# A change to a kernel

A Trainium2 kernel in raw Bass. Each change is traced through the code before it is run; then its result is given, and at the end why.

## The inputs

From the reference program:

~~~python
kernel_name = 'mk_prb_d2_jaxref_r8_f9c1cd'
~~~

The reference program's inputs, by name, type and shape:

~~~text
L0_attn_x: float32 [32, 256, 128]
L0_attn_Wq: float32 [128, 128]
L0_attn_bq: float32 [128]
L0_attn_Wdown: float32 [128, 32]
L0_attn_bdown: float32 [32]
L0_attn_Wup: float32 [32, 256]
L0_attn_bup: float32 [256]
L0_attn_Wout: float32 [128, 128]
L0_attn_bout: float32 [128]
L0_ffn_W_gate: float32 [128, 8]
L0_ffn_W_in: float32 [8, 128, 512]
L0_ffn_b_in: float32 [8, 512]
L0_ffn_W_out: float32 [8, 512, 128]
L0_ffn_b_out: float32 [8, 128]
L1_attn_W_in: float32 [128, 384]
L1_attn_b_in: float32 [384]
L1_attn_k0: float32 [1, 128, 128]
L1_attn_k1: float32 [1, 128, 128]
L1_attn_gamma: float32 [128]
L1_attn_beta: float32 [128]
L1_attn_W_out: float32 [128, 128]
L1_attn_b_out: float32 [128]
L1_ffn_gate_w: float32 [8, 128]
L1_ffn_w1: float32 [8, 128, 512]
L1_ffn_b1: float32 [8, 512]
L1_ffn_w2: float32 [8, 512, 128]
L1_ffn_b2: float32 [8, 128]
~~~

## The kernel

This version passes the check below. Parts that the changes do not touch are left out, as marked.

~~~python
import concourse.bass as bass
from concourse import mybir
from contextlib import ExitStack
P = 128
BATCH, TIME, D = 32, 256, 128
BLKS = TIME // P
NT = BATCH * BLKS
H, DH = 16, 8
LAT = 32
E, HID = 8, 512
MK = HID // P
FT = 256
# ... lines 13 to 15 left out
DR = D + 2
# ... lines 17 to 20 left out
SCALE = float(DH) ** -0.5
EPS = 1e-5
BIG = 3.0e38
C_ID, C_TRI, C_R8, C_THR, C_IOTA = 0, P, 2 * P, 2 * P + E, 2 * P + E + NT * P // FT
C_END = C_IOTA + NFL + 2
NTHR = NT * P // FT
W_Q, W_G0, W_O0, W_IN1, W_G1, W_O1, W_GAM, W_BET, W_END = 0, 128, 136, 264, 648, 656, 784, 785, 786
R_END = 1024
B_QKV, B_O0, B_IN1, B_O1, B_END = 0, 3 * D, 4 * D, 7 * D, 8 * D
WCAT = HID + MK * D + MK
NPAIR = NT // 2
NG = NT // 4
OWN = 11
T_FIRST = 10
QKV_APART = T_FIRST + 2
def tiles_of(b):
# ... lines 37 to 43 stand in the diff
    fp32, bf16, i32, u32 = mybir.dt.float32, mybir.dt.bfloat16, mybir.dt.int32, mybir.dt.uint32
    ALU, ACT, AX = mybir.AluOpType, mybir.ActivationFunctionType, mybir.AxisListType
    ds = bass.ds
    ctx = ExitStack()
    with ctx:
        def sb(name, shape, dt=fp32):
            return ctx.enter_context(nc.sbuf_tensor(name, shape, dt))
        def sem(name):
            return ctx.enter_context(nc.semaphore(name))
        def dram(name, shape, dt=fp32):
            return nc.dram_tensor(name, shape, dt, kind="Internal").ap()
        sorted_x = [dram(f"sorted_x{n}", (NFILL * FILL * P, DR)) for n in range(2)]
        y_d = [dram(f"y_tok{n}", (2 * TOKS + FILL * P, D)) for n in range(2)]
        xt_d = dram("xt_d", (NG, P, 4 * P))
        bo3_d = [dram(f"bo3_{n}", (3, E * D), bf16) for n in range(2)]
        b3_d = dram("b3_d", (3, B_END), bf16)
        res_d = dram("res_d", (P, NT * D))
        X = sb("X", [P, NT, D])
        XN = sb("XN", [P, NT, DR])
        BG = sb("BG", [P, 16384])
        FF = sb("FF", [P, 8736])
# ... lines 65 to 74 left out
        xg = sb("xg", [P, 2, 4 * P])
# ... lines 76 to 79 left out
        rstd = sb("rstd", [P, 2, NT])
        shift = sb("shift", [P, 2, NT])
# ... lines 82 to 105 left out
        OT = BG[:, 15456:15712]
        Y0 = BG[:, 0:8192].rearrange("p (s c n) -> p s c n", s=4, c=8)
        xT0 = BG[:, 0:4096].rearrange("p (s n) -> p s n", s=8)
        biasf = BG[0:E, 8192:8576]
        biasr = BG[0:E, 8576:8960]
        bias3 = BG[0:E, 8960:9536].bitcast(bf16).rearrange("p (i n) -> p i n", i=3)
        kvf = BG[0:1, 9536:9792]
        kvr = BG[0:1, 9792:10048]
        kv3 = BG[0:1, 10048:10432].bitcast(bf16).rearrange("p (i n) -> p i n", i=3)
        inf = BG[0:1, 10432:10816]
        inr = BG[0:1, 10816:11200]
        in3 = BG[0:1, 11200:11776].bitcast(bf16).rearrange("p (i n) -> p i n", i=3)
        V = BG[:, 0:8192]
        X1 = BG[:, 8192:16384]
        R = X1.rearrange("p (j d) -> p j d", d=D)
        X2 = X[:, :, :].rearrange("p j d -> p (j d)")
# ... lines 122 to 133 stand in the diff
        pat = TPB[:, 3072:3072 + FILL * DR]
        rts = [[a[:, i * 512:(i + 1) * 512].rearrange("p (j e) -> p j e", e=E) for i in range(7)] for a in (FF, TPB)]
        rcmps = [a[:, 3072:3072 + NFL * E] for a in (FF, TPB)]
        patr = pat.rearrange("p (r d) -> p r d", r=FILL)
        tp = [a.rearrange("p (c n) -> p c n", c=8) for a in (TPB[:, 0:2048], TPB[:, 2048:4096], FF[:, 5664:7712])]
        ps = [ctx.enter_context(nc.psum_tensor(f"ps{i}", [P, 512], fp32)) for i in range(8)]
        psH = ps[0:4]
        psT, psY, psQ, psA = ps[4:8]
        psC = [psQ, psA]
        psS = [psH[2], psH[3]]
        psO = [psH[2], psH[3], psQ, psA]
        psV = [psT, psY, psH[0], psH[1]]
        psP = psA
        s_x = [sem(f"x_loaded{i}") for i in range(4)]
        s_cst = sem("weights_loaded")
        s_w3 = sem("kv_weights_loaded")
# ... lines 150 to 170 left out
        s_shift = sem("shift_ready")
        s_tr = sem("xn_transposed")
        s_xt = sem("xT_ready")
        s_gate = sem("gate_logits")
        s_xtst = [sem(f"xT_stored{i}") for i in range(8)]
        s_ex = sem("gate_exp")
        s_rin = sem("route_exp_in")
        s_tot = sem("route_totals")
        s_rank = sem("route_counts_in")
        s_rows = sem("row_indices_ready")
        s_route = sem("routed")
        s_sc = sem("rows_scattered")
        s_w = [sem(f"expert_tile_loaded{i}") for i in range(4)]
        s_xs = [sem(f"rows_loaded{i}") for i in range(4)]
        s_XT = sem("rows_transposed")
        s_xsT = sem("xsT_ready")
        s_H = sem("hidden_psum")
        s_gelu = sem("hidden_ready")
        s_Y = sem("expert_out_psum")
        s_yev = sem("expert_out_ready")
        s_ysc = [sem(f"expert_out_scattered{i}") for i in range(4)]
        s_yl = [sem(f"token_outputs_loaded{i}") for i in range(4)]
        s_xp = [sem(f"xp_loaded{i}") for i in range(4)]
        s_qps = sem("qkv_psum")
        s_qkv = sem("qkv_ready")
        s_pp = sem("pool_product_halves")
        s_own = sem("vector_products_ready")
        s_S = sem("scores_psum")
        s_sub = sem("scores_ready")
        s_exp = sem("probs_ready")
        s_pv = sem("values_weighted")
        s_on = sem("heads_ready")
        s_ot = sem("heads_transposed")
        s_otsb = sem("headsT_ready")
# ... lines 205 to 213 stand in the diff
        s_pev = sem("projection_ready")
        s_gps = sem("second_gate_psum")
        s_gev = sem("second_gate_ready")
        s_tp = [sem(f"toeplitz_loaded{i}") for i in range(3)]
        s_cmm = sem("conv_psum")
        s_cev = sem("conv_ready")
        s_cg = sem("conv_gathered")
        s_ctr = sem("conv_transposed")
        s_cT = sem("convT_ready")
        s_ops = sem("conv_out_psum")
        s_oev = sem("conv_out_added")
        s_out = sem("out_stored")
        block = ctx.enter_context(nc.Block())
        x_v = x.rearrange("b (k p) d -> p k b d", p=P)
        out_v = out.rearrange("b (k p) d -> p k b d", p=P)
        sx_v = [t[0:NF * FT, :].rearrange("(f p r) d -> f p (r d)", p=P, r=FR) for t in sorted_x]
        fill_v = [t.rearrange("(c p r) d -> c p (r d)", p=P, r=FILL) for t in sorted_x]
# ... lines 231 to 236 stand in the diff
            if n > 0:
                eng.wait_ge(s, n)
        def qk_product(eng, b, t, h0=0, n=H):
            q = qkv[:, b % 4, t, h0 * DH:(h0 + n) * DH].rearrange("p (h e) -> p h e", h=n)
            k = qkv[:, b % 4, t, D:2 * D].rearrange("p (g e) -> p g e", g=H)
            o = t * 2048 + h0 * D
            return eng.tensor_tensor(
                prod[:, b % 2, o:o + n * D].rearrange("p (h g e) -> p h g e", h=n, g=H),
                q[:, :, None, :].to_broadcast([P, n, H, DH]), k[:, None, :, :].to_broadcast([P, n, H, DH]), ALU.mult)
        @block.sync
        def _(sp):
            for c in range(4):
                k, b0 = c // 2, (c % 2) * 16
                sp.dma_start(X[:, c * 16:(c + 1) * 16, :], x_v[:, k, b0:b0 + 16, :]).then_inc(s_x[c], 16)
            xt_pairs = xt_d.rearrange("g p (h n) -> g h p n", h=2)
            def fill(layer, c):
                sp.dma_start(fill_v[layer][c, :, :], pat).then_inc(s_zf[layer], 16)
            def load_xp(m):
                wait(sp, s_qps, 2 * (m - 4) + 2)
                sp.dma_start(xp[:, m % 4, :], xt_pairs[m // 2, m % 2, :, :]).then_inc(s_xp[m % 4], 16)
            sp.wait_ge(s_pat, 1)
            for c in range(NFILL - NG):
                fill(0, c)
            for g in range(NG):
                sp.wait_ge(s_xt, g + 1)
                sp.dma_start(xt_d[g, :, :], xT0[:, g % 8, :]).then_inc(s_xtst[g % 8], 16)
                fill(0, NFILL - NG + g)
                if g == 1:
                    for s in range(2):
                        sp.wait_ge(s_xtst[s], 16)
                    for m in range(4):
                        load_xp(m)
            for s in range(8):
                sp.wait_ge(s_xtst[s], 16 * (NG // 8))
            def load_rows(layer, f):
                G = layer * NF + f
                sp.dma_start(xs[:, G % 4, :, :].rearrange("p r n -> p (r n)"), sx_v[layer][f, :, :])\
                    .then_inc(s_xs[G % 4], 16)
            def load_weights(layer, f):
                G = layer * NF + f
                e = sp.value_load(eid[0:1, f:f + 1], min_val=0, max_val=E - 1)
                sp.dma_start(wc[:, G % 4, :], moe[layer][ds(e, 1), :, :].rearrange("a p n -> p (a n)"))\
                    .then_inc(s_w[G % 4], 16)
                sp.dma_start(bo[0:3, G % 4, :], bo3_d[layer][:, ds(e * D, D)]).then_inc(s_w[G % 4], 16)
            def first_tiles(layer):
                sp.wait_ge(s_route, layer + 1)
                for f in range(4):
                    load_weights(layer, f)
                sp.wait_ge(s_sc, 16 * 2 * NT * (layer + 1))
                for f in range(4):
                    load_rows(layer, f)
            def tile_ahead(layer, f):
                sp.wait_ge(s_yev, layer * NF + f - 3)
                load_rows(layer, f)
                load_weights(layer, f)
            def store_out(i):
                sp.wait_ge(s_oev, 2 * i + 2)
                sp.wait_ge(s_comb, 8 + i + 1)
                k, b0 = i // 4, (i % 4) * 8
                sp.dma_start(out_v[:, k, b0:b0 + 8, :], R[:, 8 * i:8 * i + 8, :]).then_inc(s_out, 16)
            def load_outputs(layer):
                for s in range(4):
# ... lines 299 to 310 stand in the diff
            sp.wait_ge(s_bo3st, 32)
            for m in range(4, T_FIRST + 4):
                load_xp(m)
                for c in range(2 * (m - 4), min(2 * (m - 4) + 2, NFILL)):
                    fill(1, c)
            first_tiles(0)
            for b in range(T_FIRST, LAST_STEP + 1):
                if b + 4 < NPAIR:
                    load_xp(b + 4)
                for f in tiles_of(b):
                    if f + 4 < NF:
                        tile_ahead(0, f + 4)
            load_outputs(0)
            for i in range(8):
                sp.wait_ge(s_comb, i + 1)
                sp.dma_start(res_d[:, i * 1024:(i + 1) * 1024], X2[:, i * 1024:(i + 1) * 1024]).then_inc(s_resst, 16)
            def conv_matrices(cv):
                for n in range(D // 8):
                    N = 16 * cv + n
                    wait(sp, s_cmm, N - 2)
                    if N == 2:
                        sp.wait_ge(s_gps, NG)
                    src = bass.AP(kpad[cv].tensor, n * (8 * 3 * TAPS) + cv, [[1, P], [3 * TAPS, 8], [1, 2 * P]])
                    sp.dma_start(tp[N % 3], src).then_inc(s_tp[N % 3], 16)
            sp.wait_ge(s_zf[1], 16 * NFILL)
            sp.wait_ge(s_route, 2)
            conv_matrices(0)
            conv_matrices(1)
            sp.wait_ge(s_cev, 16)
            first_tiles(1)
            for f in range(4, NF):
                if f == 8:
                    sp.wait_ge(s_resst, 16 * 8)
                if 8 <= f < 16:
                    i = f - 8
                    sp.dma_start(X1[:, i * 1024:(i + 1) * 1024], res_d[:, i * 1024:(i + 1) * 1024]).then_inc(s_resld, 16)
# ... lines 347 to 350 left out
            sp.wait_ge(s_out, 16 * 8)
            for n in range(2):
                sp.wait_ge(s_zf[n], 16 * NFILL)
        @block.gpsimd
        def _(pool):
            psteps = [0]
            def plink(ins):
                psteps[0] += 1
                ins.then_inc(s_pst, 1)
                pool.wait_ge(s_pst, psteps[0])
            plink(pool.memset(pat, 0.0))
# ... lines 362 to 364 left out
            def split(dst, src, left):
                plink(pool.tensor_copy(dst[:, 0, :], src))
                plink(pool.tensor_tensor(left, src, dst[:, 0, :], ALU.subtract))
                plink(pool.tensor_copy(dst[:, 1, :], left))
                plink(pool.tensor_tensor(left, left, dst[:, 1, :], ALU.subtract))
                plink(pool.tensor_copy(dst[:, 2, :], left))
# ... lines 371 to 388 left out
            pool.wait_ge(s_b3xst, 16)
            pool.dma_start(b3[0:3, B_IN1:B_O1], b3_d[:, B_IN1:B_O1]).then_inc(s_b3x, 16)
            def beside_tensor_engine(layer, n):
                if layer == 0:
                    if n >= 14 and n % 6 == 2:
                        b, half = divmod((n - 14) // 6, 2)
                        if half:
                            wait(pool, s_pv, b)
                        else:
                            pool.wait_ge(s_own, b + 2)
                elif n < 34:
                    if n >= 6 and n % 4 == 2:
                        pool.wait_ge(s_pps, min(14 + n // 2, NT // 2))
                elif n >= 40 and n % 6 == 4:
                    pool.wait_ge(s_cmm, min((n - 40) // 3 + 1, 2 * D // 8))
            def scatter(layer):
# ... lines 405 to 411 stand in the diff
                    plink(pool.tensor_copy(XN[:, :, D].bitcast(u32), tags[:, k, :]))
                    for j in range(NT):
                        beside_tensor_engine(layer, k * NT + j)
                        pool.indirect_dma_start(
                            sorted_x[layer], bass.IndirectOffsetOnAxis(ap=idx[:, k, j:j + 1], axis=0),
                            XN[:, j, :], None).then_inc(s_sc, 16)
            def scatter_outputs(layer, f):
                G = layer * NF + f
                pool.wait_ge(s_yev, G + 1)
                for r in range(FR):
                    pool.indirect_dma_start(
                        y_d[layer], bass.IndirectOffsetOnAxis(ap=yidx[:, G % 4, r:r + 1], axis=0),
                        ys[:, G % 4, r * D:(r + 1) * D], None).then_inc(s_ysc[G % 4], 16)
            scatter(0)
            for b in range(OWN - 1, LAST_STEP + 1):
                late = [f - 3 for f in tiles_of(b) if f >= 3]
                if b + 1 < NPAIR:
                    pool.wait_ge(s_qkv, 2 * (b + 1) + 2)
                    pool.wait_ge(s_sub, b + 1)
                    for t in range(2):
                        qk_product(pool, b + 1, t).then_inc(s_pp, 1)
                for f in late:
# ... lines 434 to 442 stand in the diff
            act.dma_start(rws, rows).then_inc(s_cst, 16)
            act.dma_start(biasf[:, 0:D], rows.rearrange("a (r d) -> (a r) d", d=D)).then_inc(s_bf, 16)
            act.dma_start(cst[:, :], consts).then_inc(s_cst, 16)
            act.dma_start(w1s[:, :], w128).then_inc(s_cst, 16)
            for layer in range(2):
                act.dma_start(biasf[:, (1 + layer) * D:(2 + layer) * D], bout_d[layer]).then_inc(s_bf, 16)
            def copy_xT(layer, g):
                G = layer * NG + g
                act.wait_ge(s_tr, G + 1)
                if layer == 0:
                    wait(act, s_gate, G - 7)
                    wait(act, s_xtst[g % 8], 16 * (g // 8))
                    act.copy(xT0[:, g % 8, :], psH[g % 2][:, :]).then_inc(s_xt, 1)
                else:
                    act.copy(HT[:, g, :], psH[g % 4][:, :]).then_inc(s_xt, 1)
            def std_dev(n, j0, j1, norms):
                act.wait_ge(s_var, n)
                act.activation(sdev[:, 0:norms, j0:j1], var[:, 0:norms, j0:j1], ACT.Sqrt).then_inc(s_rstd, 1)
            def rows_T(layer, f):
                G = layer * NF + f
                act.wait_ge(s_XT, G + 1)
                wait(act, s_H, 2 * (G - 2) + 2)
                act.copy(xsT[:, G % 2, :], psT[:, 0:FT]).then_inc(s_xsT, 1)
            def gelus(layer, f):
                G = layer * NF + f
                wait(act, s_Y, G - 1)
# ... lines 469 to 474 left out
            def expert_evac(layer, f):
                G = layer * NF + f
                act.wait_ge(s_Y, G + 1)
                wait(act, s_ysc[G % 4], 32 * (G // 4))
# ... lines 479 to 483 left out
            def evac_qkv(m, t):
                bank = qkv_bank(m, t)
                act.wait_ge(s_qps, 2 * m + t + 1)
                if t == 0:
                    wait(act, s_pv, m - 3)
                if m < OWN:
                    if t == 0:
                        wait(act, s_own, m - 1)
                    for dst, c in ((psH[m % 2][:, t * D:(t + 1) * D], 0), (qkv[:, m % 4, t, D:2 * D], D)):
                        act.copy(dst.rearrange("p (e h) -> p e h", e=DH),
# ... lines 494 to 497 left out
            def pair_heads(b):
                act.wait_ge(s_ot, b + 1)
                wait(act, s_ao, b)
                act.copy(OT, psQ[:, 0:256]).then_inc(s_otsb, 1)
            def pair_exp(b):
                act.wait_ge(s_sub, b + 1)
                wait(act, s_pv, b)
                act.activation(psP[:, :], S[:, b % 2, :], ACT.Exp, scale=SCALE).then_inc(s_exp, 1)
            std_dev(1, *FIRST[0], 1)
            std_dev(2, *FIRST[1], 1)
            for g in range(8):
                copy_xT(0, g)
            std_dev(3, *FIRST[2], 1)
            for g in range(8, 12):
                copy_xT(0, g)
            std_dev(4, *FIRST[3], 1)
            for g in range(12, NG):
                copy_xT(0, g)
# ... lines 516 to 523 left out
            for b in range(LAST_STEP + 1):
# ... lines 525 to 528 left out
                for c in range(max(len(tiles), 3)):
                    if c < len(tiles):
                        gelus(0, tiles[c])
                    if c == 0 and 3 <= b < NPAIR + 3:
                        pair_heads(b - 3)
                    if c == 2 and b + 2 < NPAIR:
                        evac_qkv(b + 2, 0)
                    if c == (1 if b < T_FIRST else 2) and b < NPAIR:
                        pair_exp(b)
                    if c < len(tiles) and tiles[c] > 0:
                        expert_evac(0, tiles[c] - 1)
                    if c < len(tiles) and tiles[c] + 2 < NF:
                        rows_T(0, tiles[c] + 2)
                    if c < len(tiles) and tiles[c] == NF - 1:
                        expert_evac(0, NF - 1)
                    if c == 2 and b + 2 < NPAIR:
# ... lines 545 to 567 stand in the diff
            act.wait_ge(s_xt, 2 * NG)
            reverse(0)
            reverse(1)
            act.wait_ge(s_rin, 2)
# ... lines 572 to 578 stand in the diff
            for u in range(NT // 2):
                act.wait_ge(s_pps, u + 1)
                act.copy(VX1j[:, 2 * u:2 * u + 2, :], psV[u % 4][:, :].rearrange("p (j n) -> p j n", j=2))\
                    .then_inc(s_pev, 1)
                if u % 2 == 1 and u // 2 + 2 < NG:
                    reverse(u // 2 + 2)
            rows_T(1, 0)
            rows_T(1, 1)
            for f in range(NF):
                gelus(1, f)
                if f > 0:
                    expert_evac(1, f - 1)
                if f + 2 < NF:
                    rows_T(1, f + 2)
            expert_evac(1, NF - 1)
            def out_T(g):
                act.wait_ge(s_ctr, g + 1)
                wait(act, s_ops, g - 1)
                act.copy(xT[:, g % 2, :], psH[g % 2][:, :]).then_inc(s_cT, 1)
            for g in range(NG):
                out_T(g)
        @block.tensor
        def _(pe):
# ... lines 602 to 618 left out
            def transposes_and_gates(layer, wg):
                if layer == 1:
                    pe.wait_ge(s_xup, NPAIR)
                    pe.wait_ge(s_qkv, 2 * NPAIR)
                    pe.wait_ge(s_gelu, NF)
                    pe.wait_ge(s_yev, NF)
                def gates(g):
                    pe.wait_ge(s_xt, NG * layer + g + 1)
                    if layer == 0 and g == 12:
                        pe.wait_ge(s_inf, 1)
                    for k in range(4):
                        j = 4 * g + k
                        bank, c0 = (psQ, j * E) if j < 48 else (psA, (j - 48) * E)
                        n = min(P, 512 - c0)
                        src = xT0[:, g % 8, :] if layer == 0 else HT[:, g, :]
                        t = pe.matmul(bank[:, c0:c0 + n], src[:, k * P:(k + 1) * P],
                                      w1s[:, wg:wg + n], start=True, stop=True)
                    t.then_inc(s_gate, 1)
                for g in range(NG):
                    if layer == 0:
                        bank = psH[g % 2]
                        pe.wait_ge(s_xn, g + 1)
# ... lines 641 to 647 stand in the diff
                        t = pe.transpose(bank[:, k * P:(k + 1) * P], src, ident)
                    t.then_inc(s_tr, 1)
                    if g > 0:
                        gates(g - 1)
                gates(NG - 1)
            def route_counts(layer):
                pe.wait_ge(s_rank, layer + 1)
                pe.matmul(psA[:, 0:E], tri, small[:, 0, :], start=True, stop=True)
                pe.matmul(psA[:, E:2 * E], ones[:, :], small[:, 0, :], start=True, stop=True).then_inc(s_tot, 1)
            def rows_X(layer, f):
                G = layer * NF + f
                pe.wait_ge(s_xs[G % 4], 16 * (G // 4 + 1))
                wait(pe, s_xsT, G)
                for r in range(FR):
                    t = pe.transpose(psT[:, r * P:(r + 1) * P], xs[:, G % 4, r, 0:D], ident)
                t.then_inc(s_XT, 1)
            def hidden(layer, f):
# ... lines 665 to 667 left out
                wait(pe, s_gelu, G - 1)
# ... lines 669 to 675 left out
            def expert_out(layer, f):
                G = layer * NF + f
                pe.wait_ge(s_gelu, G + 1)
                wait(pe, s_yev, G)
# ... lines 680 to 687 left out
            def heads_T(b):
                pe.wait_ge(s_on, b + 1)
                pe.wait_ge(s_qkv, 2 * min(b + 5, NPAIR))
                wait(pe, s_xup, b)
# ... lines 692 to 702 left out
            def sum_products(b):
                pe.wait_ge(s_own, b + 1)
                wait(pe, s_sub, b - 1)
# ... lines 706 to 710 left out
            def qkv_tile(m, t):
# ... lines 712 to 714 left out
                if m < QKV_APART:
                    wait(pe, s_qkv, 2 * m - 1 + t)
                else:
                    pe.wait_ge(s_qkv, 2 * m + t)
                    if t == 0:
                        wait(pe, s_xup, m - 4)
# ... lines 721 to 732 left out
            for b in range(LAST_STEP + 1):
# ... lines 734 to 737 left out
                for c in range(max(len(tiles), 3)):
                    if c == 1 and 3 <= b < NPAIR + 3:
# ... lines 740 to 746 left out
                    if c == 0 and 3 <= b < NPAIR + 3:
                        heads_T(b - 3)
                    if c == 2 and b + 2 < NPAIR:
# ... lines 750 to 754 left out
                    if c == 2 and b + 2 < NPAIR:
                        qkv_tile(b + 2, 1)
            transposes_and_gates(1, W_G1)
            def project(u):
                wait(pe, s_pev, u - 3)
# ... lines 760 to 770 left out
            def project_gate2(g):
                wait(pe, s_gev, g - 1)
# ... lines 773 to 781 left out
            for u in range(NT // 2):
# ... lines 783 to 785 left out
                if u >= NT // 2 - NG + 2:
                    project_gate2(u - (NT // 2 - NG + 2))
            for g in range(NG - 2, NG):
                project_gate2(g)
            pe.wait_ge(s_pev, NT // 2)
            def convolution(cv):
                diag = P if cv == 0 else 0
                for n in range(D // 8):
                    N = 16 * cv + n
                    pe.wait_ge(s_tp[N % 3], 16 * (N // 3 + 1))
                    wait(pe, s_cev, N - 1)
# ... lines 797 to 817 left out
            def out_tiles_T(g):
                pe.wait_ge(s_cg, g + 1)
                wait(pe, s_cT, g - 1)
                for k in range(4):
                    t = pe.transpose(psH[g % 2][:, k * P:(k + 1) * P], X[:, 4 * g + k, :], ident)
                t.then_inc(s_ctr, 1)
            def out_project(g):
                pe.wait_ge(s_cT, g + 1)
                wait(pe, s_oev, g - 3)
# ... lines 827 to 834 left out
            for g in range(NG):
                if g + 1 < NG:
# ... lines 837 to 839 left out
        def _(dve):
# ... lines 841 to 845 left out
            def link(ins):
                dve.wait_ge(s_v, mark(ins))
# ... lines 848 to 853 left out
            def variance(j0, j1, norms):
                me, qe, mo, qo = (stats[:, j0:j1, i] for i in (1, 2, 4, 5))
                mn, rv, tm = mean[:, j0:j1], rawv[:, j0:j1], tmp[:, 0, j0:j1]
                dve.tensor_tensor(mn, me, mo, ALU.add)
                dve.tensor_tensor(rv, qe, qo, ALU.add)
                link(dve.tensor_tensor(tm, me, mo, ALU.subtract))
                link(dve.scalar_tensor_tensor(out=tm, in0=tm, scalar=0.25, in1=tm, op0=ALU.mult, op1=ALU.mult))
                link(dve.scalar_tensor_tensor(out=rv, in0=rv, scalar=1.0 / D, in1=tm, op0=ALU.mult, op1=ALU.add))
                t = dve.tensor_scalar(var[:, 0, j0:j1], rv, 1.0, EPS, ALU.mult, ALU.add)
                if norms == 2:
                    t = dve.tensor_scalar(var[:, 1, j0:j1], rv, 1.0 + EPS, EPS * EPS, ALU.mult, ALU.add)
                t.then_inc(s_var, 1)
            def inverse_root(n, j0, j1, norms):
                r, v, t, sd = (a[:, 0:norms, j0:j1] for a in (rstd, var, tmp, sdev))
# ... lines 868 to 870 left out
                link(dve.tensor_tensor(t, r, r, ALU.mult))
                link(dve.scalar_tensor_tensor(out=t, in0=t, scalar=-0.5, in1=v, op0=ALU.mult, op1=ALU.mult))
                link(dve.scalar_tensor_tensor(out=r, in0=t, scalar=1.5, in1=r, op0=ALU.add, op1=ALU.mult))
                return dve.scalar_tensor_tensor(
                    out=shift[:, 0:norms, j0:j1], in0=mean[:, None, j0:j1].to_broadcast([P, norms, j1 - j0]), scalar=-0.5,
                    in1=r, op0=ALU.mult, op1=ALU.mult)
            def norm_rows(j):
                return dve.tensor_scalar(XN[:, j, 0:D], X[:, j, :], rstd[:, 0, j:j + 1], shift[:, 0, j:j + 1],
                                         ALU.mult, ALU.add)
            def normalise(j0, j1):
                for j in range(j0, j1):
                    t = norm_rows(j)
# ... lines 883 to 890 left out
            def route_scores(layer):
                dve.wait_ge(s_gate, NG * (layer + 1))
# ... lines 893 to 898 left out
                else:
                    rt_X, ratio = rts[1][6], best[:, 5, :]
                    dve.tensor_tensor(rt_X[:, 0:48, :], first, ratio[:, 0:48, None].to_broadcast([P, 48, E]), ALU.mult)
                    link(dve.tensor_tensor(rt_X[:, 48:NT, :], rest, ratio[:, 48:NT, None].to_broadcast([P, 16, E]),
                                           ALU.mult))
                    link(dve.tensor_reduce(m1, rt_X, AX.X, ALU.max))
                    link(dve.tensor_tensor(rt_X, rt_X, bt(m1, E), ALU.subtract))
                    dve.sem_inc(s_rin, 1)
            def route_softmax():
                rt_L, rt_X = rts[1][0], rts[1][6]
                dve.wait_ge(s_ex, 2)
                link(dve.tensor_reduce(m1, rt_X, AX.X, ALU.add))
                link(dve.reciprocal(m2, m1))
                link(dve.tensor_tensor(rt_L, rt_X, bt(m2, E), ALU.mult))
            def route_best(layer, n):
                rt_L, oh1, oh2, t0 = rts[layer][0:4]
                m, k, oh = ((m1, k1, oh1), (m2, k2, oh2))[n]
                link(dve.tensor_reduce(m, rt_L, AX.X, ALU.max))
                link(dve.tensor_tensor(t0, rt_L, bt(m, E), ALU.is_equal))
                link(dve.tensor_tensor(t0, t0, be(rank8), ALU.mult))
                link(dve.tensor_reduce(k, t0, AX.X, ALU.max))
                link(dve.tensor_tensor(oh, be(rank8), bt(k, E), ALU.is_equal))
                if n == 0:
                    link(dve.scalar_tensor_tensor(out=rt_L, in0=oh, scalar=-BIG, in1=rt_L, op0=ALU.mult, op1=ALU.add))
            def route_weights(layer):
                if layer == 0:
                    dve.wait_ge(s_ex, 1)
                    link(dve.tensor_scalar(tb, ta, 1.0, None, ALU.add))
                    link(dve.reciprocal(wt[:, 0, :], tb))
                    link(dve.tensor_tensor(wt[:, 1, :], ta, wt[:, 0, :], ALU.mult))
                else:
                    link(dve.tensor_tensor(ta, m1, m2, ALU.add))
                    link(dve.tensor_scalar(ta, ta, 1e-9, None, ALU.add))
                    link(dve.reciprocal(tb, ta))
                    dve.tensor_tensor(wt[:, 0, :], m1, tb, ALU.mult)
                    link(dve.tensor_tensor(wt[:, 1, :], m2, tb, ALU.mult))
            def route_ranks(layer):
# ... lines 936 to 939 left out
                link(dve.tensor_tensor(Mk, oh1, oh2, ALU.add))
                for e in range(E):
                    sc = dve.tensor_tensor_scan(C[:, :, e], ones[:, 0:NT], Mk[:, :, e], 0.0, ALU.mult, ALU.add)
                link(sc)
                dve.tensor_copy(small[:, 0, :], C[:, NT - 1, :]).then_inc(s_rank, 1)
            def route_offsets(layer):
# ... lines 946 to 951 left out
                link(dve.tensor_reduce(nt, cmp, AX.X, ALU.add))
                link(dve.tensor_tensor_scan(end, ones[:, 0:E], nt, 0.0, ALU.mult, ALU.add))
                link(dve.tensor_tensor(off, end, nt, ALU.subtract))
                link(dve.tensor_scalar(off, off, float(FT), -1.0, ALU.mult, ALU.add))
                link(dve.tensor_tensor(off, off, base, ALU.add))
                link(dve.tensor_tensor(C, C, be(off), ALU.add))
            def route_rows(layer):
                rt_L, oh1, oh2, t0, _, C, _ = rts[layer]
                rcmp = rcmps[layer]
                for k, oh in ((0, oh1), (1, oh2)):
                    link(dve.tensor_tensor(t0, C, oh, ALU.mult))
                    link(dve.tensor_reduce(ta, t0, AX.X, ALU.add))
# ... lines 964 to 969 left out
                link(dve.tensor_reduce(ef, ecmp, AX.X, ALU.add))
                dve.tensor_scalar(eid[:, :], ef, float(E - 1), None, ALU.min).then_inc(s_route, 1)
            def own_product(b):
                dve.wait_ge(s_qkv, 2 * b + 2)
                n = DH // 2
                for t in range(2):
                    for e0 in (0, n):
# ... lines 977 to 979 left out
                        i = dve.tensor_tensor(
                            prod[:, b % 2, o:o + n * H * H].rearrange("p (e h g) -> p e h g", e=n, h=H),
                            q[:, :, :, None].to_broadcast([P, n, H, H]), k[:, :, None, :].to_broadcast([P, n, H, H]),
                            ALU.mult)
                i.then_inc(s_own, 1)
            def scores(b):
# ... lines 986 to 989 left out
                else:
                    dve.wait_ge(s_pp, 2 * (b - OWN) + 2)
                    link(dve.tensor_reduce(S[:, b % 2, :], prod[:, b % 2, :].rearrange("p (n d) -> p n d", d=DH),
                                           AX.X, ALU.add))
                    raw = S3
                wait(dve, s_sub, b)
                link(dve.tensor_reduce(Mx, raw, AX.X, ALU.max))
                dve.tensor_tensor(S3, raw, Mx[:, :, None].to_broadcast([P, 2 * H, H]), ALU.subtract).then_inc(s_sub, 1)
            def add_heads(b):
                dve.wait_ge(s_ao, b + 1)
                xv = X[:, 2 * b:2 * b + 2, :].rearrange("p a d -> p (a d)")
                dve.tensor_tensor(xv, xv, psQ[:, 0:256], ALU.add).then_inc(s_xup, 1)
            def weighted(b):
                dve.wait_ge(s_exp, b + 1)
                summed = mark(dve.tensor_reduce(Sm, psP[:, :].rearrange("p (n g) -> p n g", g=H), AX.X, ALU.add))
                for t in range(2):
                    v = qkv[:, b % 4, t, 2 * D:3 * D].rearrange("p (e g) -> p e g", e=DH)
                    for h0 in (0, H // 2):
                        n, o, so = H // 2, t * 2048 + h0 * D, t * 256 + h0 * H
                        i = dve.tensor_tensor(
                            prodv[:, o:o + n * D].rearrange("p (h e g) -> p h e g", h=n, e=DH),
                            psP[:, so:so + n * H].rearrange("p (h g) -> p h g", h=n)[:, :, None, :]
                            .to_broadcast([P, n, DH, H]),
                            v[:, None, :, :].to_broadcast([P, n, DH, H]), ALU.mult)
                i.then_inc(s_pv, 1)
                dve.wait_ge(s_v, summed)
                inverted = mark(dve.reciprocal(Rc, Sm))
                if b >= 2:
                    add_heads(b - 2)
                dve.wait_ge(s_pv, b + 1)
                reduced = mark(dve.tensor_reduce(O, prodv.rearrange("p (n g) -> p n g", g=H), AX.X, ALU.add))
                dve.wait_ge(s_v, max(inverted, reduced))
# ... lines 1022 to 1034 stand in the diff
                i = dve.memset(a, 0.0)
            link(i)
            dve.memset(ones3[0:3, :], 1.0).then_inc(s_b3set, 1)
            dve.wait_ge(s_w3, 16)
            dve.tensor_copy(bdn[:, :], w3s[:, P + 2 * D:P + 2 * D + 1].to_broadcast([LAT, P])).then_inc(s_set, 1)
            def first_stats(n):
                stats_of(X, *FIRST[n], loads=True)
                variance(*FIRST[n], 1)
            def first_rows(n):
                link(inverse_root(n + 1, *FIRST[n], 1))
                normalise(*FIRST[n])
            first_stats(0)
            first_stats(1)
            first_rows(0)
            dve.wait_ge(s_bps, 1)
            dve.tensor_copy(kvf, psY[0:1, 0:2 * D]).then_inc(s_kv, 1)
# ... lines 1051 to 1059 left out
            route_scores(0)
            route_best(0, 0)
            route_best(0, 1)
            route_ranks(0)
            route_weights(0)
            route_offsets(0)
            route_rows(0)
            for s in range(8):
                dve.wait_ge(s_xtst[s], 16 * (NG // 8))
            own_product(0)
            dve.wait_ge(s_bo3st, 32)
            dve.wait_ge(s_b3xst, 16)
            for b in range(NPAIR + 1):
                if b + 1 < OWN:
                    own_product(b + 1)
                if b < NPAIR:
# ... lines 1076 to 1099 stand in the diff
            route_best(1, 1)
            route_ranks(1)
# ... lines 1102 to 1109 stand in the diff
                dve.tensor_copy(X2j[:, 4 * g:4 * g + 4, :], psH[2 + g % 2][:, :].rearrange("p (j n) -> p j n", j=4))\
                    .then_inc(s_gev, 1)
            def conv_gate(cv, n, gate):
                dve.wait_ge(s_cmm, 16 * cv + n + 1)
                sl = slice(512 * n, 512 * n + 512)
                dve.tensor_tensor(V[:, sl], psC[n % 2][:, :], gate[:, sl], ALU.mult).then_inc(s_cev, 1)
            dve.wait_ge(s_pev, NT // 2)
            dve.wait_ge(s_gev, NG)
            for n in range(D // 8):
                conv_gate(0, n, X1)
            for n in range(D // 8):
                conv_gate(1, n, X2)
            dve.wait_ge(s_cev, 32)
            for g in range(NG):
                dve.tensor_copy(X[:, 4 * g:4 * g + 4, :], Vj[:, 4 * g:4 * g + 4, :]).then_inc(s_cg, 1)
            dve.wait_ge(s_resld, 128)
            for i in range(8):
                rv = R[:, 8 * i:8 * i + 8, :]
                t = dve.tensor_tensor(rv, rv, XN[:, 8 * i:8 * i + 8, 0:D], ALU.add)
            link(t)
            def block_out(g):
                dve.wait_ge(s_ops, g + 1)
                rv = R[:, 4 * g:4 * g + 4, :].rearrange("p a d -> p (a d)")
                dve.tensor_tensor(rv, rv, psO[g % 4][:, :], ALU.add).then_inc(s_oev, 1)
            for g in range(4):
# ... lines 1135 to 1141 stand in the diff
def kernel(**inputs):
    import numpy as _np
    import concourse.bacc as _bacc
    from concourse import mybir as _mybir
    from concourse.bass_utils import run_bass_kernel_spmd as _run
    a = {k: _np.asarray(v) for k, v in inputs.items()}
    consts = _np.concatenate([
        _np.eye(P), _np.triu(_np.ones((P, P)), 1), _np.tile(_np.arange(E, 0, -1), (P, 1)),
        _np.tile(FT * _np.arange(NTHR), (P, 1)), _np.tile(_np.arange(NFL), (P, 1)),
        -1.0 * (_np.arange(P)[:, None] >= [[1, 2]])], 1).astype(_np.float32)
    def experts(w_in, b_in, w_out):
        return _np.concatenate([w_in, w_out.reshape(E, MK, P, D).transpose(0, 2, 1, 3).reshape(E, P, MK * D),
                                b_in.reshape(E, MK, P).transpose(0, 2, 1)], 2)
    def padded(k):
        return _np.pad(k, ((0, 0), (TAPS, TAPS)))
    arrays = {
# ... lines 1158 to 1179 left out
~~~

## The check

Each version is built for the chip and then run in the instruction-level simulator with its race detector on. The run must end, and the outputs must be finite and agree with the reference within bounds. A version can fail by a data race, a semaphore race, a deadlock, NaN or inf, wrong values, a read of memory that it has not written, or a refusal by the build. The simulator fills memory that was never written with NaN and refuses most reads of bytes that still belong to an earlier tile.

## Change 1, to the kernel above

~~~diff
--- before.py
+++ after.py
@@ -37,7 +37,8 @@
     f0, f1 = (7 * (b - T_FIRST + i) // 2 for i in range(2))
     return [f for f in range(max(f0, 0), min(f1, NF))]
 FIRST = tuple((j, j + 16) for j in range(0, NT, 16))
-ROWS_EARLY, ROWS_ACT = 3, 11
+ROWS_POOL = 8
+ROWS_PARTS = 7
 COUNTS_AT = 7
 LAST_STEP = max(NPAIR + 2, T_FIRST + 2 * NF // 7)
 def mixed_layers(nc, x, consts, w128, w32, rows, moe0, bout0, moe1, bout1, kpad0, kpad1, out):
@@ -122,12 +123,12 @@
         Vj = V.rearrange("p (d j) -> p j d", j=NT)
         VX1j = BG[:, :].rearrange("p (d j) -> p j d", j=NT)
         X2j = X2.rearrange("p (d j) -> p j d", j=NT)
-        Yr = [Y0, Y0]
         wc = FF[:, 0:4112].rearrange("p (s n) -> p s n", s=4)
         xs = FF[:, 4112:4112 + 4 * FR * DR].rearrange("p (s r n) -> p s r n", s=4, r=FR)
         xsT = FF[:, 5152:5664].rearrange("p (s n) -> p s n", s=2)
         hT = FF[:, 5664:7712].rearrange("p (s m n) -> p s m n", s=2, m=MK)
         ys = FF[:, 7712:8736].rearrange("p (s n) -> p s n", s=4)
+        Y0f = FF[:, 0:8192].rearrange("p (s c n) -> p s c n", s=4, c=8)
         HT = FF[:, 0:8192].rearrange("p (g n) -> p g n", g=NG)
         rws = TPB[0:1, 0:R_END]
         qkv = TPB[:, 0:3072].rearrange("p (s t n) -> p s t n", s=4, t=2)
@@ -205,9 +206,10 @@
         s_ao = sem("attention_out_psum")
         s_xup = sem("attention_added")
         s_comb = sem("combined")
+        s_ysum = sem("expert_outputs_summed")
         s_resst = sem("x1_stored")
         s_resld = sem("x1_loaded")
-        s_hg = sem("hn_ready")
+        s_hg = [sem(f"gate_rows{n}") for n in range(2)]
         s_xnr = sem("layer1_rows_ready")
         s_rev = sem("reversed_times_ready")
         s_pps = sem("projection_psum")
@@ -231,6 +233,8 @@
         y_v = [t[0:2 * TOKS, :].rearrange("(p n) d -> p (n d)", p=P) for t in y_d]
         moe, bout_d, kpad = [moe0, moe1], [bout0, bout1], [kpad0, kpad1]
         YW = 8 * 2 * D
+        def outputs(layer, i):
+            return Y0f[:, i, :, :] if layer == 0 and i < 4 else Y0[:, i % 4, :, :]
         def qkv_bank(m, t):
             return (psT, psY)[t] if m < QKV_APART else psQ
         def wait(eng, s, n):
@@ -299,12 +303,12 @@
                     last = max(G for G in range((layer + 1) * NF) if G % 4 == s)
                     sp.wait_ge(s_ysc[s], 32 * (last // 4 + 1))
                 for i in range(8):
-                    if layer == 0 and i == 0:
+                    if layer == 0 and i == 4:
                         sp.wait_ge(s_sub, NPAIR)
                     if layer == 1 and i == 0:
                         sp.wait_ge(s_cg, NG)
-                    wait(sp, s_comb, 8 * layer + i - 3 if i >= 4 else 0)
-                    sp.dma_start(Yr[layer][:, i % 4, :, :].rearrange("p c n -> p (c n)"),
+                    wait(sp, s_comb, 8 + i - 3 if layer == 1 and i >= 4 else 0)
+                    sp.dma_start(outputs(layer, i).rearrange("p c n -> p (c n)"),
                                  y_v[layer][:, i * YW:(i + 1) * YW]).then_inc(s_yl[i % 4], 16)
                     if layer == 1 and i >= 4:
                         store_out(i - 4)
@@ -405,7 +409,7 @@
                 pool.wait_ge(s_rows, layer + 1)
                 pool.wait_ge(s_zf[layer], 16 * NFILL)
                 if layer == 1:
-                    pool.wait_ge(s_xnr, 8)
+                    pool.wait_ge(s_xnr, ROWS_PARTS)
                 for k in range(2):
                     wait(pool, s_sc, 16 * NT * (2 * layer + k))
                     pool.tensor_copy(XN[:, :, D + 1], wt[:, k, :])
@@ -434,9 +438,27 @@
                     scatter_outputs(0, f)
             for f in range(NF - 3, NF):
                 scatter_outputs(0, f)
+            def add_outputs(layer, i):
+                pool.wait_ge(s_yl[i % 4], 16 * (2 * layer + i // 4 + 1))
+                y = outputs(layer, i)
+                return pool.tensor_tensor(y[:, :, 0:D], y[:, :, 0:D], y[:, :, D:2 * D], ALU.add)
+            for i in range(8):
+                plink(add_outputs(0, i))
+                pool.wait_ge(s_xup, 4 * i + 4)
+                xv = X[:, 8 * i:8 * i + 8, :]
+                pool.tensor_tensor(xv, xv, outputs(0, i)[:, :, 0:D], ALU.add).then_inc(s_comb, 1)
+            pool.wait_ge(s_comb, 8)
+            for q in range(3):
+                pool.wait_ge(s_shift, q + 1)
+                for j in range(16 * q, 16 * q + ROWS_POOL):
+                    t = pool.tensor_scalar(XN[:, j, 0:D], X[:, j, :], rstd[:, 0, j:j + 1], shift[:, 0, j:j + 1],
+                                           ALU.mult, ALU.add)
+                t.then_inc(s_xnr, 1)
             scatter(1)
             for f in range(NF):
                 scatter_outputs(1, f)
+            for i in range(1, 7):
+                add_outputs(1, i).then_inc(s_ysum, 1)
         @block.scalar
         def _(act):
             act.dma_start(w3s[:, :], w32).then_inc(s_w3, 16)
@@ -545,23 +567,19 @@
                         evac_qkv(b + 2, 1)
             def norm_rows(dst, j, n):
                 return act.activation(dst, X[:, j, :], ACT.Identity, scale=rstd[:, n, j:j + 1], bias=shift[:, n, j:j + 1])
+            std_dev(5, 0, 16, 2)
             for q in range(4):
-                std_dev(5 + q, 16 * q, 16 * q + 16, 2)
-                if q > 0:
-                    for g in range(4 * q - 4, 4 * q):
-                        copy_xT(1, g)
                 act.wait_ge(s_shift, q + 1)
-                for g in range(4 * q, 4 * q + 4):
+                for g in (4 * q, 4 * q + 2):
                     wait(act, s_tr, NG + g - 1 if g >= 2 else 0)
                     for k in range(4):
-                        t = norm_rows(xg[:, g % 2, k * D:(k + 1) * D], 4 * g + k, 1)
-                    t.then_inc(s_hg, 1)
+                        t = norm_rows(xg[:, 0, k * D:(k + 1) * D], 4 * g + k, 1)
+                    t.then_inc(s_hg[0], 1)
+                for g in range(4 * q, 4 * q + 3):
+                    copy_xT(1, g)
                 if q < 3:
-                    for j in range(16 * q, 16 * q + ROWS_EARLY):
-                        t = norm_rows(XN[:, j, 0:D], j, 0)
-                    t.then_inc(s_xnr, 1)
-            for g in range(12, 16):
-                copy_xT(1, g)
+                    std_dev(6 + q, 16 * q + 16, 16 * q + 32, 2)
+                copy_xT(1, 4 * q + 3)
             def reverse(g):
                 act.copy(xT[:, g % 2, :].rearrange("p (k n) -> p k n", k=4),
                          HT[:, g, :].rearrange("p (k n) -> p k n", k=4)[:, :, ::-1]).then_inc(s_rev, 1)
@@ -572,7 +590,7 @@
             lg = rts[1][6].rearrange("p j e -> p (j e)")
             act.activation(lg, lg, ACT.Exp).then_inc(s_ex, 1)
             for q in range(3):
-                for j in range(16 * q + ROWS_EARLY, 16 * q + ROWS_ACT):
+                for j in range(16 * q + ROWS_POOL, 16 * q + 16):
                     t = norm_rows(XN[:, j, 0:D], j, 0)
                 t.then_inc(s_xnr, 1)
             act.wait_ge(s_comb, 8)
@@ -641,7 +659,7 @@
                         wait(pe, s_xt, g - 1)
                     else:
                         bank = psH[g % 4]
-                        pe.wait_ge(s_hg, g + 1)
+                        pe.wait_ge(s_hg[g % 2], g // 2 + 1)
                         wait(pe, s_xt, NG + g - 3 if g >= 4 else 0)
                     for k in range(4):
                         src = XN[:, 4 * g + k, 0:D] if layer == 0 else xg[:, g % 2, k * D:(k + 1) * D]
@@ -1022,13 +1040,16 @@
                 wait(dve, s_ot, b - 2)
                 dve.tensor_tensor(On[:, b % 3, :].rearrange("p (n e) -> p n e", e=DH), O.rearrange("p (n e) -> p n e", e=DH),
                                   Rc[:, :, None].to_broadcast([P, 2 * H, DH]), ALU.mult).then_inc(s_on, 1)
-            def combine(layer, dst, i):
-                dve.wait_ge(s_yl[i % 4], 16 * (2 * layer + i // 4 + 1))
-                y = Yr[layer][:, i % 4, :, :]
-                dv = dst[:, 8 * i:8 * i + 8, :]
-                link(dve.tensor_tensor(dv, dv, y[:, :, D:2 * D], ALU.add))
-                dve.tensor_tensor(dv, dv, y[:, :, 0:D], ALU.add).then_inc(s_comb, 1)
-                dve.wait_ge(s_comb, 8 * layer + i + 1)
+            def combine(i):
+                y = outputs(1, i)
+                rv = R[:, 8 * i:8 * i + 8, :]
+                if 1 <= i < 7:
+                    dve.wait_ge(s_ysum, i)
+                else:
+                    dve.wait_ge(s_yl[i % 4], 16 * (2 + i // 4 + 1))
+                    link(dve.tensor_tensor(rv, rv, y[:, :, D:2 * D], ALU.add))
+                dve.tensor_tensor(rv, rv, y[:, :, 0:D], ALU.add).then_inc(s_comb, 1)
+                dve.wait_ge(s_comb, 8 + i + 1)
             dve.memset(ones[:, :], 1.0)
             dve.memset(b3[:, :], 0.0)
             for a in (bo[:, :, :], ones3[:, :]):
@@ -1076,24 +1097,27 @@
                     scores(b)
                 if b >= 1:
                     weighted(b - 1)
-            for b in range(NPAIR - 2, NPAIR):
-                add_heads(b)
-            dve.wait_ge(s_xup, NPAIR)
+            add_heads(NPAIR - 2)
             for q in range(4):
-                for i in (2 * q, 2 * q + 1):
-                    combine(0, X, i)
+                dve.wait_ge(s_comb, 2 * q + 2)
                 stats_of(X, 16 * q, 16 * q + 16)
+                if q == 0:
+                    add_heads(NPAIR - 1)
                 variance(16 * q, 16 * q + 16, 2)
                 inverse_root(5 + q, 16 * q, 16 * q + 16, 2).then_inc(s_shift, 1)
+                dve.wait_ge(s_shift, q + 1)
+                for g in (4 * q + 1, 4 * q + 3):
+                    wait(dve, s_tr, NG + g - 1 if g >= 2 else 0)
+                    for j in range(4 * g, 4 * g + 4):
+                        t = dve.tensor_scalar(xg[:, 1, (j - 4 * g) * D:(j - 4 * g + 1) * D], X[:, j, :], rstd[:, 1, j:j + 1],
+                                              shift[:, 1, j:j + 1], ALU.mult, ALU.add)
+                    t.then_inc(s_hg[1], 1)
             ratio = best[:, 5, :]
             link(dve.tensor_tensor(ratio, rstd[:, 0, :], rstd[:, 1, :], ALU.mult))
             link(dve.tensor_tensor(ratio, ratio, var[:, 1, :], ALU.mult))
-            dve.wait_ge(s_shift, 4)
-            for q in range(4):
-                for j in range(16 * q + (ROWS_ACT if q < 3 else 0), 16 * q + 16):
-                    t = norm_rows(j)
-                if q % 2 == 1:
-                    t.then_inc(s_xnr, 1)
+            for j in range(48, NT):
+                t = norm_rows(j)
+            t.then_inc(s_xnr, 1)
             route_scores(1)
             route_softmax()
             route_best(1, 0)
@@ -1102,8 +1126,9 @@
             route_weights(1)
             route_offsets(1)
             route_rows(1)
-            dve.wait_ge(s_xnr, 8)
-            dve.wait_ge(s_hg, NG)
+            dve.wait_ge(s_xnr, ROWS_PARTS)
+            for n in range(2):
+                dve.wait_ge(s_hg[n], NG // 2)
             dve.wait_ge(s_resst, 16 * 8)
             for g in range(NG):
                 dve.wait_ge(s_gps, g + 1)
@@ -1135,7 +1160,7 @@
                 block_out(g)
             for i in range(8):
                 dve.wait_ge(s_oev, 2 * i + 2)
-                combine(1, R, i)
+                combine(i)
                 for g in (2 * i + 4, 2 * i + 5):
                     if g < NG:
                         block_out(g)
~~~

### Trace

1. The hunks in order.
 - Constants: `ROWS_EARLY, ROWS_ACT` become `ROWS_POOL = 8` and `ROWS_PARTS = 7`.
 - Views: `Yr` goes, and `Y0f` on `FF[:, 0:8192]` comes.
 - Semaphores: `s_ysum` is new, and `s_hg` becomes a list of two.
 - `outputs(layer, i)` picks `Y0f` for layer 0, i < 4, else `Y0[:, i % 4]`.
 - `load_outputs`: the `s_sub` wait moves from i = 0 to i = 4, and the `s_comb` wait now applies only to layer 1.
 - Pool: the `s_xnr` target, the layer-0 combine, 24 XN rows, and layer-1 sums counted on `s_ysum`.
 - Act: the layer-1 norm loop writes `xg` slot 0 only, with `copy_xT` and `std_dev` reordered; late XN rows change.
 - PE: the wait is on `s_hg[g % 2]`.
 - DVE: `combine` covers layer 1 only; `add_heads` moves; `xg` slot 1 is written; XN rows 48 to 63.

2. `Y0f` against the other tenants of FF. Slot i is FF columns 2048i to 2048i+2047, over `wc`, `xs`, `xsT`, `hT` and 480 columns of `ys`. Could an expert tile still be using them? `load_outputs` first runs `sp.wait_ge(s_ysc[s], 32 * (last // 4 + 1))` for all four s. Each scatter follows `s_yev`, which follows `s_Y`, so PE reads of `wc` and `hT`, and the scatter reads of `ys`, are finished. This closes.

3. `HT` also covers FF 0 to 8191. `copy_xT(1, g)` writes columns 512g, inside `Y0f` slot g // 4. For g = 0 the chain is `s_tr`, `s_hg[0]`, `s_shift` 1, `s_comb` 2, so pool has finished slots 0 and 1. For g = 12, `s_shift` 4 needs `s_comb` 8. No overlap in time remains.

4. `Y0` for i = 4 to 7 lies on BG 0 to 8191. The wait `sp.wait_ge(s_sub, NPAIR)` now precedes i = 4, before any of these four writes, with the same target of 32. The buffer is guarded.

5. The removed `s_comb` wait. Earlier, load i = 4 waited for `s_comb` 1, so load i = 0 had landed and been consumed. Now `wait(sp, s_comb, 8 + i - 3 if layer == 1 and i >= 4 else 0)` becomes `wait(sp, s_comb, 0)` in layer 0, and the helper skips n = 0. Destinations differ (`Y0f` slot 0, `Y0` slot 0), so no bytes are overwritten. But both DMAs end in `.then_inc(s_yl[i % 4], 16)`, so i = 0 and i = 4 both increment `s_yl[0]`.

6. Who waits: `pool.wait_ge(s_yl[i % 4], 16 * (2 * layer + i // 4 + 1))`, 16 for i = 0 and 32 for i = 4. Is load 0 complete before load 4 is issued? Between them `sp` has only the issue of loads 1 to 3 and the `s_sub` wait. `s_sub` reaches 32 through DVE `scores(31)`, which depends on pool's `qk_product`, not on any `s_yl` wait. Pool's `add_outputs(0, 0)` comes after its whole step loop. Nothing orders load 0's completion before load 4's increments.

7. Does one queue's order close it? The Trainium skill's DMA page states that a DMA's 16 increments come from engines that finish independently, and that two DMAs in flight sharing one semaphore let a wait pass before the first has landed. Thus 15 increments of load 0 and one of load 4 can meet the 16. The other pairs run alike: i = 1 and 5, 2 and 6, 3 and 7. Load 7 can be issued with all four first loads outstanding, and the waits for 16 on all four semaphores are ambiguous. This suspicion stays open as a real fault.

8. Is this ordinary in the kernel? Elsewhere a shared semaphore is either waited for its full total (`s_resst` 128, `s_out` 128) or reissued after its earlier load was observed (`s_tp` behind `s_cmm`, `s_xtst` behind the act wait). Layer 1 of `s_yl` keeps this: load 4 needs `s_comb` 9, which follows `combine(0)`'s wait of 48. Only layer 0 loses it.

9. `s_xup` and DVE. Pool needs `s_xup` 4, 8, up to 32. DVE runs `add_heads(30)`, waits `s_comb` 2 (which needs `s_xup` 8), takes stats of rows 0 to 15, then runs `add_heads(31)`. PE's `heads_T(31)` needs `s_xup` 31, already given. Expert tiles do not depend on `add_heads(31)`. No cycle.

10. The `xg` loop. Act writes g = 0, then g = 2 after `s_tr` NG+1; DVE writes g = 1, then g = 3 after NG+2. PE runs T0, T1, gates 0 (needs copy 0, issued by act after row block 2), T2, gates 1, T3. For q = 1, `std_dev(6)` comes after copy 2 and needs DVE's variance, which follows DVE's g = 3 rows and so T1. Last trip: act g = 14 needs T12, DVE g = 15 needs T13. Each `s_hg[n]` has one incrementing engine and ends at 8. This progresses.

11. `s_xnr`: three from pool, three from act, one from DVE, equal to `ROWS_PARTS` 7, and it is waited only in full. Rows 16q to 16q+7, 16q+8 to 16q+15 and 48 to 63 cover all 64. Pool reads `rstd` and `shift` after `s_shift`, and X after `s_comb` 8. Pool operands are all in SBUF.

12. `s_ysum`: pool adds i = 1 to 6 in order, and `combine(i)` waits for i. DVE handles i = 0 and 7 with direct `s_yl` waits of 48 and 64. Load 5 reuses slot 1 after `s_comb` 10, so after `combine(1)`. Closed.

13. Weighing: the slot, row and count changes hold. The dropped layer-0 wait leaves paired loads on one `s_yl` semaphore, with waits for 16 that increments of the later load can meet. It is met at pool's first layer-0 output sum. An early read of `Y0f` could follow from it, but the ambiguous wait itself comes first. The forecast is a semaphore race on `token_outputs_loaded`.

Verdict before the run: it fails with a semaphore race (chance of passing: 14 in 100).

### Result

The version failed with a semaphore race.

~~~text
SemaphoreRace: Pool (I-4367) waits for semaphore $165 token_outputs_loaded0 >= 16, which can be met by SP (I-1689) (incremented it to 16) and also by SP (I-1694) (incremented it to 32): on hardware the wait may pass after either.
~~~

## Trying a fix

Steps 5 to 7 found this fault: I-1689 is load 0 and I-1694 load 4, both on `token_outputs_loaded0`, and Pool's I-4367 is the wait for 16. Each later load must be issued after the earlier one's 16 are observed; the same repair covers pairs 1/5, 2/6 and 3/7.

~~~diff
--- before.py
+++ after.py
@@ -308,4 +308,6 @@
                     if layer == 1 and i == 0:
                         sp.wait_ge(s_cg, NG)
+                    if layer == 0 and i >= 4:
+                        sp.wait_ge(s_yl[i % 4], 16)
                     wait(sp, s_comb, 8 + i - 3 if layer == 1 and i >= 4 else 0)
                     sp.dma_start(outputs(layer, i).rearrange("p c n -> p (c n)"),
~~~

Each second load of a pair now follows the 16 increments of the first, so Pool's wait for 16 cannot count the later ones. The new waits depend only on loads already issued, so no cycle arises, and the separate `Y0f` and `Y0` slots still need no combine first. Layer 1 is already ordered through `s_comb`. The remaining risk is a hidden fault in the reordered `xg` loop or the late row moves. Chance of passing: 83 in 100.

The patched version passed the check.

The pass confirms that ordering each pair closes the reported race, and no hidden fault showed in this check; no chip run of the patched version is shown. It cures the fault and gives up the overlap of layer-0 loads i and i + 4. "Each later load must be issued after" is too strong: a separate completion semaphore for each of the eight loads, with the waits' counts changed, would also mend it.

## Why change 1 failed

The deciding rule is on the Trainium skill's DMA page: two DMAs in flight on one semaphore can together fill an earlier wait. Before the change, `wait(sp, s_comb, 8 * layer + i - 3 if i >= 4 else 0)` kept the pairs apart, beside guarding the bytes. On a chip Pool may sum stale bytes, so the result can be wrong, though no chip run of this kernel is shown.

The trace in hindsight. Steps 5 to 7 decided it, and they hold. The result confirms the pair on `token_outputs_loaded0`; the other three pairs have the same printed form but were not reported. Step 6's claim that `s_sub` needs no `s_yl` wait rests partly on left-out lines of `scores`. The patched version keeps the buffers, the `xg` loop and the row counts of steps 2 to 4 and 9 to 12, so its simulator pass agrees with those steps closing, without proving any hunk alone.

To carry over. When a change gives DMA loads separate buffers and drops the wait between them, check whether they still share a completion semaphore: that wait may also have kept two increments of 16 from being in flight together.
